# A change to a kernel

A Trainium2 kernel in raw Bass. Each change is traced through the code before it is run; then its result is given, and at the end why.

## The kernel

This version passes the check below. Parts that the changes do not touch are left out, as marked.

~~~python
from contextlib import ExitStack
import concourse.bass as bass
from concourse import mybir
F32 = mybir.dt.float32
F32R = mybir.dt.float32r
BF16 = mybir.dt.bfloat16
I32 = mybir.dt.int32
ALU = mybir.AluOpType
ACT = mybir.ActivationFunctionType
AX = mybir.AxisListType
P = 128
BANK = 512
EPS = 1e-6
class Lane:
    def __init__(self, engine, sem):
        self.engine, self.sem, self.count, self.passed = engine, sem, 0, {}
    def wait(self, *after):
        for sem, value in marks(after):
# ... lines 19 to 21 left out
    def do(self, emit, *after):
        self.wait(*after)
        self.count += 1
        emit(self.engine).then_inc(self.sem, 1)
        return (self.sem, self.count)
    def dma(self, port, out, in_, *after):
        self.wait(*after)
        port.count += 16
        self.engine.dma_start(out, in_).then_inc(port.sem, 16)
        return (port.sem, port.count)
# ... lines 32 to 42 left out
class Slot:
    def __init__(self, view, port=None):
        self.view, self.port, self.freed = view, port, []
class Ring:
    def __init__(self, slots):
        self.slots, self.next = slots, 0
    def take(self):
        slot = self.slots[self.next % len(self.slots)]
        self.next += 1
        return slot
    def skip_to_multiple(self, n):
        self.next = -(-self.next // n) * n
def f32(ap):
    return ap.bitcast(F32)
# ... lines 57 to 61 left out
def gemm(out, passes):
    def emit(e):
        for i, (lhsT, rhs) in enumerate(passes):
            last = e.matmul(out, lhsT, rhs, start=(i == 0), stop=(i == len(passes) - 1))
        return last
    return emit
def xattn_block(nc, dims, ins, const, out):
    B, T, D, E, M, NH, I = (dims[k] for k in ("B", "T", "D", "E", "M", "NH", "I"))
    HD, CC = D // NH, E
    CHD = CC // NH
    DT, TT, ET, MT = D // P, T // P, E // P, M // P
    assert T == BANK and D == BANK and M == 2 * BANK and HD == 32 and CHD == 16
    GH = P // HD
    L0_SCALE, SELF_SCALE, CROSS_SCALE = D ** -0.5, HD ** -0.5, CHD ** -0.5
    top = ExitStack()
    def sem(name):
        return top.enter_context(nc.semaphore(name))
# ... lines 79 to 82 left out
    sp = Lane(nc.sync, sem("sp_done"))
    all_ports = []
    def on_pool(emit, *after):
        return pool.do(emit, *after, (pool.sem, pool.count) if pool.count else None)
    def port(name):
        all_ports.append(Port(sem(name)))
        return all_ports[-1]
    def alloc(ctx, name, shape, dt=F32):
        return ctx.enter_context(nc.sbuf_tensor(name, shape, dt))
    def ring(ctx, name, n, shape, dt=F32, dma=False):
        return Ring([Slot(alloc(ctx, f"{name}{i}", shape, dt), port(f"{name}{i}_dma") if dma else None)
                     for i in range(n)])
    def pair(ctx, name, shape):
        return alloc(ctx, name + "_hi", shape, F32R), alloc(ctx, name + "_lo", shape, F32R)
# ... lines 97 to 104 left out
    def split(src, hi, lo, *after, copier=None):
        if copier is None:
            m_hi = act.do(lambda e: e.activation(hi, src, ACT.Copy), *after)
        else:
            m_hi = copier(hi, src, *after)
        m_lo = dve.do(lambda e: e.tensor_tensor(lo, src, f32(hi), ALU.subtract), *after, m_hi)
        return [m_hi, m_lo]
    hT = alloc(top, "hT", [P, B, DT, T])
# ... lines 113 to 121 left out
    VEXP, LEXP = 0, 1
    c_port = port("const_dma")
    for dst, src in ((ident[:, :], const["ident"]), (mean_w[:, :], const["mean_w"]),
# ... lines 125 to 129 left out
        consts = sp.dma(c_port, dst, src)
    eps_set = dve.do(lambda e: e.memset(eps_col[:, :], EPS))
    self_qk = nc.dram_tensor("self_qk", [B, 2, DT, 2, P, T], F32, kind="Internal").ap()
    self_v = nc.dram_tensor("self_v", [B, TT, P, D], F32, kind="Internal").ap()
    cross_k = nc.dram_tensor("cross_k", [B, ET, 2, P, M], F32, kind="Internal").ap()
    cross_v = nc.dram_tensor("cross_v", [B, MT, P, CC], F32, kind="Internal").ap()
    cross_q = nc.dram_tensor("cross_q", [B, ET, 2, P, T], F32, kind="Internal").ap()
    def norm_buffers(ctx, name, n=1, squares=2):
        return {"sq": ring(ctx, name + "_sq", squares, [P, T]), "rstd": ring(ctx, name + "_rstd", n, [P, T])}
    def square_sum(src, buf, *after):
        total = buf["rstd"].take()
        for t in range(DT):
            dst = buf["sq"].take() if t else total
            m = act.do(lambda e: e.activation(dst.view[:, :], src[:, t, :], ACT.Square), *after, dst.freed)
            if t == 0:
                added = m
            else:
                added = dve.do(lambda e: e.tensor_tensor(total.view[:, :], total.view[:, :], dst.view[:, :],
                                                         ALU.add), m, added)
                dst.freed = [added]
        return total, added
    def norm_rstd(total, ready, banks):
        bank = banks.take()
        m = pe.do(gemm(bank.view, [(mean_w[:, :], total.view[:, :])]), ready, bank.freed, consts)
        m = act.do(lambda e: e.activation(total.view[:, :], bank.view, ACT.Sqrt, bias=eps_col[:, 0:1]), m, eps_set)
        bank.freed = [m]
        return total, dve.do(lambda e: e.reciprocal(total.view[:, :], total.view[:, :]), m)
    def scaled(dst, src, norm, t, r, *after):
# ... lines 158 to 163 stand in the diff
            s = staging.take()
            rows, src = source(i)
            m = sp.dma(s.port, s.view[0:rows, 0:width], src, s.freed)
            raw = s.view[0:rows, 0:width]
            ms = split(raw, w[0][0:rows, i, 0:width], w[1][0:rows, i, 0:width], m)
            s.freed = ms
            out.append(ms)
        return out
    def pick(dst, mask, kl, ml, kv, mv, *after):
        m = act.do(lambda e: e.activation(dst, kl.view, ACT.Copy), ml, *after)
        kl.freed = [m]
        m = dve.do(lambda e: e.copy_predicated(dst, mask.bitcast(mybir.dt.uint16), kv.view), m, mv)
        kv.freed = [m]
        return m
    def bank_ring(first, n, width=1):
        return Ring([Slot(psum[:, first + i * width:first + (i + 1) * width, :] if width > 1 else psum[:, first + i, :])
# ... lines 180 to 182 left out
    every = slice(None)
    until_b = top.enter_context(ExitStack())
    cos = alloc(until_b, "cos", [P, T])
    sin = alloc(until_b, "sin", [P, T])
    turn_r = alloc(until_b, "turn_r", [P, P], F32R)
    is_v_row = alloc(until_b, "is_v_row", [P, B * TT, 1], BF16)
    with ExitStack() as ph:
        wm = pair(ph, "wm", [P, DT, E])
        wmT = pair(ph, "wmT", [P, ET, D])
        wgT = pair(ph, "wgT", [P, DT, D])
        wc = pair(ph, "wc", [P, ET, D])
        ckv = pair(ph, "ckv", [P, ET, 2 * CC])
        banks = bank_ring(0, 8)
        def load_x(b):
            h_ready[b] = sp.dma(port(f"x{b}_dma"), hT[:, b, :, :], ins["xT"][b].rearrange("(t p) n -> p t n", p=P))
        load_x(0)
        with ExitStack() as setup:
# ... lines 200 to 225 left out
            m1 = dve.do(lambda e: e.memset(picked[:, VEXP, :, T - 1:T], 0.0))
            m2 = dve.do(lambda e: e.tensor_tensor(picked[:, VEXP, :, 0:T - 1], types_f[:, :, 0:T - 1],
# ... lines 228 to 233 left out
            cols = ins["mask_cols"].rearrange("p (b t) -> p b t", b=B)
# ... lines 235 to 238 left out
            m1 = dve.do(lambda e: e.tensor_scalar(f1[:, :, :], this[:, :, :], 1.0, None, ALU.is_equal), ma)
            m2 = dve.do(lambda e: e.tensor_scalar(f2[:, :, :], following[:, :, :], 1.0, None, ALU.is_equal), mb, mc)
# ... lines 241 to 272 left out
        probs = ring(ph, "probs", 1, [P, M])
# ... lines 274 to 280 left out
        ready = {}
# ... lines 282 to 284 left out
        def take_memT(b):
            ready["memT"] = []
            for f in range(ET):
                for half in range(2):
                    s = mem_in.take()
                    cols = slice(half * T, (half + 1) * T)
# ... lines 291 to 293 left out
        def take_mem(b):
            ready["mem"] = []
            for quarter in range(4):
                s = mem_in.take()
                tiles = slice(quarter * MT // 4, (quarter + 1) * MT // 4)
                src = ins["ctx"][b].rearrange("(t p) e -> p t e", p=P)[:, tiles, :]
# ... lines 300 to 310 left out
        def cross_keys(b, i, half):
            cols = slice(half * BANK, (half + 1) * BANK)
# ... lines 313 to 327 left out
        def scores(qt):
            banks.skip_to_multiple(2)
            at = banks.next % 8
# ... lines 331 to 336 left out
            st, p = stat.take(), probs.take()
# ... lines 338 to 348 left out
        def turn_probs(qt, p, ready_p):
            out = []
            for half in range(2):
                k = banks.take()
                def emit(e):
                    for j in range(4):
                        at = (4 * half + j) * P
                        last = e.transpose(k.view[:, j * P:(j + 1) * P], p.view[:, at:at + P], ident[:, :])
                    return last
                turned = pe.do(emit, ready_p, k.freed)
                dst = slice(4 * half, 4 * half + 4), slice(qt * P, (qt + 1) * P)
# ... lines 360 to 369 left out
        for b in range(B):
# ... lines 371 to 393 left out
            for i in range(ET):
                k = banks.take()
                m = pe.do(gemm(k.view, products([(T_(mem, every, t, slice(i * P, i * P + P)),
                                                  T_(probsT, every, t, every)) for t in range(MT)])),
                          ready["mem"], free["probsT_in"], k.freed)
                k.freed = split(k.view, qT[0][:, i, :], qT[1][:, i, :], m, scored)
                a_ready += [k.freed]
            free["probsT"] = free["mem"] = [m]
            for f in range(DT):
                fcols = slice(f * P, (f + 1) * P)
                kz, kc = banks.take(), banks.take()
# ... lines 405 to 409 left out
                m = dve.do(lambda e: e.tensor_tensor(g.view[:, :], kz.view, zx[:, f, :], ALU.add),
                           mz, ready["zx"], g.freed)
# ... lines 412 to 417 left out
                h_ready[b] = dve.do(lambda e: e.tensor_tensor(hT[:, b, f, :], hT[:, b, f, :], g.view[:, :],
                                                              ALU.add), m, h_ready[b])
                g.freed = [h_ready[b]]
            free["qT"] = [mc]
            def finish_norm(b, total, m):
                r, m = norm_rstd(total, m, banks)
                for f in range(DT):
                    h_ready[b] = scaled(hT[:, b, f, :], hT[:, b, f, :], 0, f, r, m)
                r.freed = [h_ready[b]]
            rms = (b, *square_sum(hT[:, b, :, :], nb, h_ready[b]))
        finish_norm(*rms)
        barrier()
    with ExitStack() as ph:
        W3 = 3 * D
        wv = pair(ph, "wv_qkv", [P, DT, W3])
        wl = pair(ph, "wl_qkv", [P, DT, W3])
# ... lines 434 to 440 stand in the diff
        prod = ring(ph, "prod", 1, [P, T])
        qk_out = Ring([Slot(pair(ph, f"qk{i}", [P, T]), port(f"qk{i}_dma")) for i in range(2)])
        v_out = ring(ph, "sv_out", 1, [P, D], dma=True)
        w_ready = {}
        def load_part(part):
            cols = slice(part * D, (part + 1) * D)
            for x, w, name in ((LEXP, wl, "l_qkv"), (VEXP, wv, "v_qkv")):
                w_ready[x, part] = []
                for t in range(DT):
                    s = staging.take()
                    m = sp.dma(s.port, s.view[:, :], ins[name][t * P:(t + 1) * P, cols], s.freed)
                    s.freed = split(s.view[:, :], w[0][:, t, cols], w[1][:, t, cols], m)
                    w_ready[x, part] += [s.freed]
# ... lines 454 to 466 stand in the diff
            for expert, w in ((LEXP, wl), (VEXP, wv)):
                k = banks.take()
                pairs = [(T_(w, every, t, wcols), T_(x.view, every, t, xcols)) for t in range(DT)]
                m = pe.do(gemm(k.view, products([(c, a) for a, c in pairs] if rows else pairs)),
                          x.ready, w_ready[expert, part], k.freed)
                out.append((k, m))
            return out
        def rotate(b, part, f, s, hl, ms):
            kr = banks.take()
            mr = pe.do(gemm(kr.view, [(turn_r[:, :], hl.view[1][:, :]), (turn_r[:, :], hl.view[0][:, :])]),
                       ms, kr.freed)
            hl.freed = [mr]
            p = prod.take()
            m1 = dve.do(lambda e: e.tensor_tensor(s.view[:, :], s.view[:, :], cos[:, :], ALU.mult), ms)
            m2 = dve.do(lambda e: e.tensor_tensor(p.view[:, :], kr.view, sin[:, :], ALU.mult), mr, p.freed)
            kr.freed = [m2]
            m = on_pool(lambda e: e.tensor_tensor(s.view[:, :], s.view[:, :], p.view[:, :], ALU.add), m1, m2)
            p.freed = [m]
            o = qk_out.take()
            s.freed = split(s.view[:, :], o.view[0][:, :], o.view[1][:, :], m, o.freed)
            sp.dma(o.port, self_qk[b, part, f, 0, :, :], f32(o.view[0][:, :]), s.freed)
            o.freed = [sp.dma(o.port, self_qk[b, part, f, 1, :, :], f32(o.view[1][:, :]))]
# ... lines 489 to 491 left out
        for b in range(B):
            for i in range(2 * DT):
                part, f = divmod(i, DT)
                (kl, ml), (kv, mv) = expert_banks(x, slice(part * D + f * P, part * D + (f + 1) * P), every, part,
# ... lines 496 to 498 left out
                s = raw.take()
                m = pick(s.view[:, :], picked[:, VEXP, b, :], kl, ml, kv, mv, s.freed)
                hl = raw_hl.take()
                turning = (b, part, f, s, hl, split(s.view[:, :], hl.view[0][:, :], hl.view[1][:, :], m, hl.freed))
                if b == 0 and i in (1, 4):
                    load_part(1 + i // 4)
                if b + 1 < B and i == 4:
                    following_x = normed(b + 1)
            for t in range(TT):
                (kl, ml), (kv, mv) = expert_banks(x, slice(2 * D, W3), slice(t * P, (t + 1) * P), 2, True)
                if t == 0:
                    rotate(*turning)
                    turning = None
                s = v_out.take()
                mask = is_v_row[:, b * TT + t, :].to_broadcast([P, D])
                m = pick(s.view[:, :], mask, kl, ml, kv, mv, s.freed)
                s.freed = [sp.dma(s.port, self_v[b, t, :, :], s.view[:, :], m)]
            x.freed = [mv]
            x = following_x
# ... lines 518 to 526 stand in the diff
            st = stage[g]
            h, c = divmod(unit, chunks)
            s = score_sets.take()
            m = pe.do(set_views["row"](s, st, h, row_blocks[c]), st["loaded"], s.freed)
            s.freed = [dve.do(lambda e: e.tensor_reduce(
                st["max"].view[:, h * TT + col:h * TT + col + 1], view, AX.X, ALU.max), m, st["max"].freed)
                for col, view in set_views["maxima"](s, row_blocks[c])]
            st["maxed"] += s.freed
        def maxima_to_rows(g):
            st = stage[g]
            k = misc.take()
            n = G * TT
            m = pe.do(lambda e: e.transpose(k.view[0:n, 0:P], st["max"].view[:, 0:n], ident[:, :]),
                      st["maxed"], k.freed)
            st["max"].freed = [m]
            neg = bufs["neg"].take()
            m1 = dve.do(lambda e: e.tensor_scalar(neg.view[0][0:n, :], k.view[0:n, 0:P], -1.0, None, ALU.mult),
                        m, neg.freed)
            m2 = dve.do(lambda e: e.scalar_tensor_tensor(out=neg.view[1][0:n, :], in0=k.view[0:n, 0:P], scalar=-1.0,
                                                         in1=f32(neg.view[0][0:n, :]), op0=ALU.mult,
                                                         op1=ALU.subtract), m1)
            k.freed = [m1, m2]
            for part in range(2):
                row = f32(st["q"].view[neg_rows + part:neg_rows + part + 1, :, :]).rearrange(
                    "o h (t n) -> o (h t) n", n=P)
                st["neg_in"] = sp.dma(neg.port, row, f32(neg.view[part][0:n, :]), m1, m2)
            neg.freed = [st["neg_in"]]
        def exps(g, unit):
            st = stage[g]
            h, c = divmod(unit, chunks)
# ... lines 557 to 567 stand in the diff
            first = h % heads_per_out == 0 and c == 0
            last = h % heads_per_out == heads_per_out - 1 and c == chunks - 1
            if first:
                st["acc"] = accs.take()
# ... lines 572 to 597 stand in the diff
                yield
            m = dve.do(lambda e: e.tensor_tensor(ctx.view[:, :], ctx.view[:, :], sums.view[:, :], ALU.mult), ms)
            sums.freed = [m]
            yield from finish(n, ctx, m)
        def start(g):
# ... lines 603 to 610 stand in the diff
            turning, due = due, []
            while rows_done < min(groups * units, rows_by(n)):
                rows_of(*divmod(rows_done, units))
                rows_done += 1
                if rows_done % units == 0:
                    (due if rows_done > n + units else turning).append(rows_done // units - 1)
# ... lines 617 to 622 stand in the diff
                done, at, *operands = waiting.pop(0)
                m = values(done, at, *operands)
                if at == units - 1:
                    stage[done]["v_done"](m)
                for tasks in (side, closing):
                    for task in tasks[:1]:
                        if next(task, "over") == "over":
                            tasks.remove(task)
        drain(closing)
        drain(side)
    def drain(tasks):
        while tasks:
            for _ in tasks.pop(0):
                pass
    def stack(ctx, name, width, n_rows):
        return alloc(ctx, name, [n_rows, 4, width], F32R)
    with ExitStack() as ph:
        NEG = 3 * HD
        wdv, wdl = pair(ph, "wdv", [P, DT, D]), pair(ph, "wdl", [P, DT, D])
        q_ring = Ring([Slot(stack(ph, f"sq{i}", T, P)) for i in range(3)])
        k_ring = Ring([Slot(stack(ph, f"sk{i}", T, P)) for i in range(3)])
        for r_, n_ in ((q_ring, "sq"), (k_ring, "sk")):
            for i, s in enumerate(r_.slots):
                s.ports = [port(f"{n_}{i}_{j}_dma") for j in range(3)]
        VW = 2 * HD
        VEND = TT * NH * VW
        v_ring = ring(ph, "sv", 2, [P, VEND + VW])
        v_rows = ring(ph, "sv_rows", 1, [P, D], dma=True)
        bufs = {"max": ring(ph, "smax", 3, [P, 4 * TT]),
                "neg": Ring([Slot(pair(ph, f"sneg{i}", [4 * TT, P]), port(f"sneg{i}_dma")) for i in range(2)]),
                "probs": ring(ph, "sprobs", 3, [P, 1280]),
                "sums": ring(ph, "ssums", 2, [P, T]), "ctx": ring(ph, "sctx", 2, [P, T])}
        xs = pair(ph, "cx", [P, DT, T])
        xe = ring(ph, "cxe", 2, [P, T], dma=True)
        for s in k_ring.slots:
# ... lines 658 to 660 left out
        for vs in v_ring.slots:
# ... lines 662 to 667 left out
        state = {}
        def load_group(g):
            b, f = divmod(g, DT)
            q, k = q_ring.take(), k_ring.take()
            ms = []
            for s, part, order in ((q, 0, (0, 1, 0)), (k, 1, (0, 0, 1))):
                for j, hl in enumerate(order):
                    src = self_qk[b, part, f, hl, :, :].rearrange("(h r) t -> r h t", h=GH)
                    ms.append(sp.dma(s.ports[j], f32(s.view[j * HD:(j + 1) * HD, :, :]), src, s.freed))
            def v_lhs(h, t):
                head = f * GH + h
                at = (t * NH + head) * VW
                return vs.view[:, at:at + P]
            def v_done(m):
                if f == DT - 1:
                    vs.freed = [m]
            vs, v_ready = values_of(b, f)
            return {"q": q, "k": k, "loaded": ms, "v_lhs": v_lhs, "v_ready": v_ready, "v_done": v_done}
        def values_of(b, f):
            if f == 0:
                vs = v_ring.take()
                vms = []
                for t in range(TT):
                    r_ = v_rows.take()
                    m = sp.dma(r_.port, r_.view[:, :], self_v[b, t, :, :], r_.freed)
                    dst = vs.view[:, t * NH * VW:(t + 1) * NH * VW].rearrange("p (h w) -> p h w", w=VW)[:, :, 0:HD]
                    src = r_.view[:, :].rearrange("p (h w) -> p h w", w=HD)
                    vms.append(on_pool(lambda e, dst=dst, src=src: e.tensor_copy(dst, src), m, vs.freed))
                    r_.freed = vms[-1:]
                state["v"] = vs, vms
            return state["v"]
        def flat(s):
            return s.view.rearrange("p a n -> p (a n)")
        def row_scores(s, st, h, blocks):
            def emit(e):
                for i in blocks:
                    n = P * (i + 1)
                    at = at_of[n]
# ... lines 706 to 708 left out
                    last = e.matmul(o[:, at + n - P:at + n], ident16[:, :], causal[:, 0, :], start=False, stop=True,
                                    skip_group_check=True)
                return last
            return emit
        def col_scores(s, st, h, blocks):
            def emit(e):
                for j in blocks:
                    n = T - P * j
                    at = at_of[n]
# ... lines 718 to 720 left out
                    last = e.matmul(o[:, at:at + P], ident16[:, :], causal[:, 1, :], start=False, stop=True,
                                    skip_group_check=True)
# ... lines 723 to 728 left out
        def pv_blocks(blocks):
            return [(j, slice(j * P, T), slice(at_of[T - j * P], at_of[T - j * P] + T - j * P)) for j in blocks]
        xs_free, xs_ready, side = [], {}, []
        def finish(n, ctx, m):
            b, f = divmod(n, DT)
            yield
            if f == 0:
                drain(side)
            ctx.freed = split(ctx.view[:, :], xs[0][:, f, :], xs[1][:, f, :], m, xs_free)
            xs_ready.setdefault(b, []).append(ctx.freed)
            if f == DT - 1:
                side.append(dense(b))
        def dense(b):
            for f in range(DT):
                yield
                both = []
                for w, w_ready in ((wdl, wdl_ready), (wdv, wdv_ready)):
                    k = outs.take()
                    pairs = [(T_(w, every, t, slice(f * P, (f + 1) * P)), T_(xs, every, t, every)) for t in range(DT)]
                    both.append((k, pe.do(gemm(k.view, products(pairs)), xs_ready[b], w_ready, k.freed)))
# ... lines 749 to 751 left out
                h_ready[b] = dve.do(lambda e: e.tensor_tensor(hT[:, b, f, :], hT[:, b, f, :], s.view[:, :], ALU.add),
                                    m, h_ready[b])
                s.freed = [h_ready[b]]
            xs_free[:] = [mv]
        attention(B * DT, GH, sets, outs, outs, bufs, load_group, [range(TT)], [range(TT)],
                  SELF_SCALE, views, NEG, pv_blocks, 1, finish, side, lag=2, group_slots=3,
                  rows_by=lambda n: n + GH + 3)
        barrier()
    with ExitStack() as ph:
        wcq = pair(ph, "wcq", [P, DT, CC])
        staging = ring(ph, "cq_stage", 4, [P, CC], dma=True)
        nb = norm_buffers(ph, "n2", n=B)
        tmp = ring(ph, "cn_tmp", 2, [P, T])
        cns = Ring([Slot(pair(ph, f"cn{i}", [P, DT, T])) for i in range(2)])
        q_out = Ring([Slot(pair(ph, f"cq{i}", [P, T]), port(f"cq{i}_dma")) for i in range(2)])
# ... lines 767 to 781 stand in the diff
                                                  T_(cn.view, every, t, every)) for t in range(DT)])),
                          ms, wcq_ready, k.freed)
                s = q_out.take()
                k.freed = split(k.view, s.view[0][:, :], s.view[1][:, :], m, s.freed)
                sp.dma(s.port, cross_q[b, i, 0, :, :], f32(s.view[0][:, :]), k.freed)
                s.freed = [sp.dma(s.port, cross_q[b, i, 1, :, :], f32(s.view[1][:, :]))]
            cn.freed = [m]
        barrier()
    with ExitStack() as ph:
        NEG = 4 * CHD + 32
        wcd = pair(ph, "wcd", [P, ET, D])
        q_ring = Ring([Slot(stack(ph, f"xq{i}", T, P)) for i in range(2)])
        k_ring = Ring([Slot(stack(ph, f"xk{i}", M, P)) for i in range(2)])
# ... lines 795 to 820 stand in the diff
        GPT = P // (4 * CHD)
        state = {}
        def load_group(g):
            b, i = divmod(g, NH // 4)
            f, part0 = i // GPT, (i % GPT) * 4 * CHD
            q, k = q_ring.take(), k_ring.take()
            ms = []
            for s, dram, order in ((q, cross_q, (0, 1, 0, 1)), (k, cross_k, (0, 0, 1, 1))):
# ... lines 829 to 857 stand in the diff
                for half in range(2):
                    last = e.matmul(s.view[:, half, :], st["q"].view[0:NEG, h, i * P:(i + 1) * P],
                                    st["k"].view[0:NEG, h, half * BANK:(half + 1) * BANK], start=True, stop=True)
                return last
            return emit
        def col_scores(s, st, h, blocks):
            def emit(e):
                for n, j in enumerate(blocks):
                    last = e.matmul(s.view[:, n, :], st["k"].view[0:NEG + 2, h, j * P:(j + 1) * P],
                                    st["q"].view[0:NEG + 2, h, :], start=True, stop=True)
                return last
            return emit
        views = {"row": row_scores, "col": col_scores,
                 "maxima": lambda s, blocks: [(blocks[0], s.view.rearrange("p a n -> p (a n)"))],
                 "used": lambda s: s.view.rearrange("p a n -> p (a n)")}
        def pv_blocks(blocks):
            return [(j, slice(0, T), slice(n * BANK, (n + 1) * BANK)) for n, j in enumerate(blocks)]
        side, cs_free, cs_ready = [], [], {}
        def finish(n, ctx, m):
            b, f = divmod(n, ET)
            yield
            if f == 0:
                drain(side)
            ctx.freed = split(ctx.view[:, :], cs[0][:, f, :], cs[1][:, f, :], m, cs_free)
            cs_ready.setdefault(b, []).append(ctx.freed)
            if f == ET - 1:
                side.append(dense(b))
        def dense(b):
            for f in range(DT):
                yield
                k = outs.take()
                m = pe.do(gemm(k.view, products([(T_(wcd, every, t, slice(f * P, f * P + P)), T_(cs, every, t, every))
                                                 for t in range(ET)])), cs_ready[b], wcd_ready, k.freed)
                h_ready[b] = dve.do(lambda e: e.tensor_tensor(hT[:, b, f, :], hT[:, b, f, :], k.view, ALU.add),
                                    m, h_ready[b])
                k.freed = [h_ready[b]]
            cs_free[:] = [m]
        def rows_by(n):
            g, unit = divmod(n, 4 * TT)
# ... lines 897 to 903 stand in the diff
        xn = pair(ph, "mn", [P, B * DT, T])
        tmp = ring(ph, "mtmp", 2, [P, T])
        nb = norm_buffers(ph, "n3", 1)
        up_w = Ring([Slot(pair(ph, f"up_w{i}", [P, 4 * DT, P])) for i in range(2)])
        down_w = Ring([Slot(pair(ph, f"down_w{i}", [P, 2, D])) for i in range(2)])
        up_stage = ring(ph, "up_stage", 2, [P, DT, P], dma=True)
        down_stage = ring(ph, "down_stage", 1, [P, D], dma=True)
        act_buf = ring(ph, "silu", 2, [P, T])
        hid = Ring([Slot([pair(ph, f"hid{i}_{x}", [P, T]) for x in "vl"]) for i in range(2)])
# ... lines 913 to 928 stand in the diff
            ums, dms = [], []
            for j, name in enumerate(("v_gate", "v_up", "l_gate", "l_up")):
                s = up_stage.take()
                m = sp.dma(s.port, s.view[:, :, 0:n],
                           ins[name].rearrange("(t p) i -> p t i", p=P)[:, :, i * P:i * P + n], s.freed)
                s.freed = split(s.view[:, :, 0:n], u.view[0][:, j * DT:(j + 1) * DT, 0:n],
                                u.view[1][:, j * DT:(j + 1) * DT, 0:n], m, u.freed)
                ums += [s.freed]
            for x, name in enumerate(("v_down", "l_down")):
                s = down_stage.take()
                m = sp.dma(s.port, s.view[0:n, :], ins[name][i * P:i * P + n, :], s.freed)
                s.freed = split(s.view[0:n, :], d.view[0][0:n, x, :], d.view[1][0:n, x, :], m, d.freed)
                dms += [s.freed]
            return n, u, d, ums, dms
        def hidden(b, tile):
            n, u, d, ums, dms = tile
            hd = hid.take()
            ready = []
            for x in (VEXP, LEXP):
                kg, ku = gu_banks.take(), gu_banks.take()
                done = []
                for j, k in ((2 * x, kg), (2 * x + 1, ku)):
                    done.append(pe.do(gemm(k.view[0:n, :], products(
                        [(T_(u.view, every, j * DT + t, slice(0, n)), T_(xn, every, b * DT + t, every))
                         for t in range(DT)])), xn_ready[b], ums, k.freed))
# ... lines 954 to 962 left out
                a.freed = split(a.view[0:n, :], hd.view[x][0][0:n, :], hd.view[x][1][0:n, :], m, hd.freed)
                ready += [a.freed]
            u.freed = done
            return hd, ready
        def down(b, tile, hd, ready):
            n, u, d, ums, dms = tile
            for f in range(DT):
                k = o_banks.take()
                m = pe.do(gemm(k.view, products(
                    [((d.view[0][0:n, x, f * P:(f + 1) * P], d.view[1][0:n, x, f * P:(f + 1) * P]),
                      (hd.view[x][0][0:n, :], hd.view[x][1][0:n, :])) for x in (VEXP, LEXP)])),
                    ready, dms, k.freed)
                h_ready[b] = dve.do(lambda e, f=f, k=k, b=b: e.tensor_tensor(hT[:, b, f, :], hT[:, b, f, :], k.view,
                                                                             ALU.add), m, h_ready[b])
                k.freed = [h_ready[b]]
            hd.freed = [m]
            d.freed = [m]
        def write_out(b):
# ... lines 981 to 990 stand in the diff
                        write_out(pend[0])
                pend = now
                if b == 1 and i + 1 < IT:
                    following = load_tile(i + 1)
            tile = following
        down(*pend)
        write_out(B - 1)
        sp.wait(stores)
    top.close()
_NAMES = {"ctx": "ctx_1024", "pos": "pos_1xS", "mask": "mask_BxS_ik0"}
_NAMES.update({n: "L0_xattn_" + n for n in ("W_mem", "W_gate", "b_gate", "norm_w")})
# ... lines 1002 to 1005 left out
def constants(T, D, NH):
    import numpy as np
    HD = D // NH
# ... lines 1009 to 1016 left out
    at = np.arange(P)
    low = np.where(at[None, :] > at[:, None], -1e38, 0.0)
    return {
        "ident": np.eye(P, dtype=np.float32), "mean_w": np.full((P, P), 1.0 / D, np.float32),
        "causal": np.stack([low, low.T], axis=1).astype(np.float32),
        "rope": rope, "turn": turn,
        "row_no": (np.arange(T // P)[None, :] * P + at[:, None]).astype(np.float32),
    }
def kernel(**inputs):
# ... lines 1026 to 1038 left out
    B, D, T = arrays["xT"].shape
    M, E = arrays["ctx"].shape[1:]
    dims = dict(B=B, T=T, D=D, E=E, M=M, NH=16, I=arrays["v_gate"].shape[1])
    for views, of, suffix in ((ins, dict(arrays), "_dram"), (const, constants(T, D, dims["NH"]), "_const")):
        for name, a in of.items():
            arrays.pop(name, None)
            arrays[name + suffix] = a
            views[name] = nc.dram_tensor(name + suffix, a.shape, mybir.dt.from_np(a.dtype),
# ... lines 1047 to 1051 left out
~~~

## The check

Each version is built for the chip and then run in the instruction-level simulator with its race detector on. The run must end, and the outputs must be finite and agree with the reference within bounds. A version can fail by a data race, a semaphore race, a deadlock, NaN or inf, wrong values, a read of memory that it has not written, or a refusal by the build. The simulator fills memory that was never written with NaN and refuses most reads of bytes that still belong to an earlier tile.

## Change 1, to the kernel above

~~~diff
--- before.py
+++ after.py
@@ -158,6 +158,21 @@
         return dve.do(lambda e: e.scalar_tensor_tensor(out=dst, in0=src, scalar=norm_ws[:, norm, t:t + 1],
                                                        in1=r.view[:, :], op0=ALU.mult, op1=ALU.mult),
                       *after, consts)
+    def normalised(jobs, tmp, r, rm):
+        out, pending = [], []
+        def low(s, lo, hi, m, m_hi):
+            s.freed = [dve.do(lambda e: e.tensor_tensor(lo, s.view[:, :], f32(hi), ALU.subtract), m, m_hi)]
+            out.append([m_hi, s.freed])
+        for src, norm, t, hi, lo, after in jobs:
+            s = tmp.take()
+            m = scaled(s.view[:, :], src, norm, t, r, rm, s.freed)
+            m_hi = act.do(lambda e: e.activation(hi, s.view[:, :], ACT.Copy), m, after)
+            pending.append((s, lo, hi, [m, after], m_hi))
+            r.freed = [m]
+            if len(pending) > 1:
+                low(*pending.pop(0))
+        low(*pending.pop(0))
+        return out
     def load_split(w, n, source, staging, width):
         out = []
         for i in range(n):
@@ -434,7 +449,7 @@
         staging = ring(ph, "qkv_stage", 2, [P, D], dma=True)
         banks = bank_ring(0, 8)
         xs = Ring([Slot(pair(ph, f"xn{i}", [P, DT, T])) for i in range(2)])
-        tmp = ring(ph, "xn_tmp", 1, [P, T])
+        tmp = ring(ph, "xn_tmp", 2, [P, T])
         nb = norm_buffers(ph, "n1", squares=1)
         raw = ring(ph, "raw", 2, [P, T])
         raw_hl = Ring([Slot(pair(ph, "raw_hl", [P, T]))])
@@ -454,13 +469,8 @@
         def normed(b):
             r, rm = norm_rstd(*square_sum(hT[:, b, :, :], nb, h_ready[b]), banks)
             x = xs.take()
-            x.ready = []
-            for t in range(DT):
-                s = tmp.take()
-                m = scaled(s.view[:, :], hT[:, b, t, :], 1, t, r, rm, s.freed)
-                s.freed = split(s.view[:, :], x.view[0][:, t, :], x.view[1][:, t, :], m, x.freed)
-                x.ready += [s.freed]
-            r.freed = [m]
+            x.ready = normalised([(hT[:, b, t, :], 1, t, x.view[0][:, t, :], x.view[1][:, t, :], x.freed)
+                                  for t in range(DT)], tmp, r, rm)
             return x
         def expert_banks(x, wcols, xcols, part, rows):
             out = []
@@ -518,9 +528,11 @@
         barrier()
     until_b.close()
     def attention(groups, G, score_sets, accs, misc, bufs, load_group, row_blocks, col_blocks, scale,
-                  set_views, neg_rows, pv_blocks, heads_per_out, finish, side, lag, group_slots, rows_by):
+                  set_views, neg_rows, pv_blocks, heads_per_out, finish, side, lag, group_slots, rows_by,
+                  split_probs=None):
         stage = {}
         closing = []
+        unsplit = []
         chunks = len(col_blocks)
         units = G * chunks
         def rows_of(g, unit):
@@ -557,11 +569,26 @@
             s = score_sets.take()
             m = pe.do(set_views["col"](s, st, h, col_blocks[c]), st["neg_in"], s.freed)
             p = bufs["probs"].take()
+            ready = []
+            if split_probs:
+                hl = bufs["probs_hl"].take()
+                ready = [act.do(lambda e: e.activation(hl.view[0][:, :], set_views["used"](s), ACT.Exp, scale=scale),
+                                m, hl.freed)]
             s.freed = [act.do(lambda e: e.activation(p.view[:, :], set_views["used"](s), ACT.Exp, scale=scale),
                               m, p.freed)]
             if unit == units - 1:
                 st["q"].freed = st["k"].freed = [m]
+            if split_probs:
+                unsplit.append((p, hl, ready, s.freed))
+                return hl, ready
             return p, s.freed
+        def low_probs(p, hl, ready, exped):
+            parts = []
+            for cols, put in ((slice(0, split_probs), dve.do), (slice(split_probs, None), on_pool)):
+                parts.append(put(lambda e: e.tensor_tensor(hl.view[1][:, cols], p.view[:, cols],
+                                                           f32(hl.view[0][:, cols]), ALU.subtract), ready, exped))
+            p.freed = parts
+            ready.extend(parts)
         def values(g, unit, p, ready):
             st = stage[g]
             h, c = divmod(unit, chunks)
@@ -572,26 +599,39 @@
             acc = st["acc"]
             parts = list(pv_blocks(col_blocks[c]))
             def emit(e):
+                whole = p.view[::-1] if split_probs else [p.view]
                 for n, (block, cols, pcols) in enumerate(parts):
-                    x = e.matmul(acc.view[:, cols], st["v_lhs"](h, block), p.view[:, pcols],
-                                 start=first and n == 0, stop=last and n == len(parts) - 1, skip_group_check=True)
+                    for part, probs in enumerate(whole):
+                        x = e.matmul(acc.view[:, cols], st["v_lhs"](h, block), probs[:, pcols],
+                                     start=first and n == part == 0,
+                                     stop=last and n == len(parts) - 1 and part == len(whole) - 1,
+                                     skip_group_check=True)
                 return x
             m = pe.do(emit, ready, st["v_ready"], acc.freed if first else None)
             p.freed = [m]
             if last:
+                at = 64 if split_probs else 32
                 n = (g * G + h) // heads_per_out
                 rows = slice(32 * (n % 4), 32 * (n % 4) + 32)
                 if n % 4 == 0:
-                    stage["o"] = bufs["ctx"].take(), bufs["sums"].take(), []
-                ctx, sums, ms = stage["o"]
+                    low = bufs["low"].take() if split_probs else None
+                    stage["o"] = bufs["ctx"].take(), bufs["sums"].take(), low, []
+                ctx, sums, low, ms = stage["o"]
                 m1 = act.do(lambda e: e.activation(ctx.view[rows, :], acc.view[0:32, :], ACT.Copy), m, ctx.freed)
-                m2 = dve.do(lambda e: e.tensor_copy(sums.view[rows, :], acc.view[32:64, :]), m, sums.freed)
+                m2 = dve.do(lambda e: e.tensor_copy(sums.view[rows, :], acc.view[at:at + 32, :]), m, sums.freed)
                 acc.freed = [m1, m2]
-                ms += [m1, m2]
+                if low:
+                    acc.freed += [act.do(lambda e: e.activation(low.view[rows, :], acc.view[32:64, :], ACT.Copy),
+                                         m, low.freed)]
+                ms += acc.freed
                 if n % 4 == 3:
-                    closing.append(close(n // 4, ctx, sums, ms))
+                    closing.append(close(n // 4, ctx, sums, low, ms))
             return m
-        def close(n, ctx, sums, ms):
+        def close(n, ctx, sums, low, ms):
+            if low:
+                yield
+                ms = [dve.do(lambda e: e.tensor_tensor(ctx.view[:, :], ctx.view[:, :], low.view[:, :], ALU.add), ms)]
+                low.freed = ms
             for half in range(2):
                 cols = slice(half * T // 2, (half + 1) * T // 2)
                 ms = [dve.do(lambda e: e.reciprocal(sums.view[:, cols], sums.view[:, cols]), ms)]
@@ -603,8 +643,11 @@
             stage[g] = load_group(g)
             stage[g]["max"] = bufs["max"].take()
             stage[g]["maxed"] = []
+            if "spread" in stage[g]:
+                closing.append(stage[g]["spread"])
         for g in range(min(groups, group_slots)):
             start(g)
+        drain(closing)
         rows_done, due, waiting = 0, [], []
         for n in range(groups * units):
             g, unit = divmod(n, units)
@@ -617,6 +660,8 @@
             for ready_group in turning:
                 maxima_to_rows(ready_group)
             waiting.append((g, unit, *exps(g, unit)))
+            while len(unsplit) > (n < groups * units - 1):
+                low_probs(*unsplit.pop(0))
             if unit == units - 1 and g + group_slots < groups:
                 start(g + group_slots)
             while len(waiting) > lag or (waiting and n == groups * units - 1):
@@ -767,15 +812,11 @@
         banks = bank_ring(0, 8)
         wcq_ready = load_split(wcq, DT, lambda i: (P, ins["cq_w"][i * P:(i + 1) * P, :]), staging, CC)
         sums = [square_sum(hT[:, b, :, :], nb, h_ready[b]) for b in range(B)]
+        rstds = [norm_rstd(*sums[b], banks) for b in range(B)]
         for b in range(B):
-            r, rm = norm_rstd(*sums[b], banks)
             cn = cns.take()
-            ms = []
-            for t in range(DT):
-                s = tmp.take()
-                m = scaled(s.view[:, :], hT[:, b, t, :], 2, t, r, rm, s.freed)
-                s.freed = split(s.view[:, :], cn.view[0][:, t, :], cn.view[1][:, t, :], m, cn.freed)
-                ms += [s.freed]
+            ms = normalised([(hT[:, b, t, :], 2, t, cn.view[0][:, t, :], cn.view[1][:, t, :], cn.freed)
+                             for t in range(DT)], tmp, *rstds[b])
             for i in range(ET):
                 k = banks.take()
                 m = pe.do(gemm(k.view, products([(T_(wcq, every, t, slice(i * P, i * P + P)),
@@ -795,26 +836,28 @@
         for r_, n_ in ((q_ring, "xq"), (k_ring, "xk")):
             for i, s in enumerate(r_.slots):
                 s.ports = [port(f"{n_}{i}_{j}_dma") for j in range(4)]
-        VW = 4 * CHD
-        VEND = MT * NH * VW
-        v_ring = ring(ph, "xv", 2, [P, VEND + VW])
-        v_rows = ring(ph, "xv_rows", 2, [P, CC], dma=True)
+        VW = 6 * CHD
+        VEND = MT * 4 * VW
+        v_ring = Ring([Slot(alloc(ph, f"xv{i}", [P, VEND + 2 * CHD], F32R)) for i in range(3)])
+        v_rows = ring(ph, "xv_rows", 2, [P, MT, 4 * CHD], dma=True)
         bufs = {"max": ring(ph, "xmax", 2, [P, 4 * TT]),
                 "neg": Ring([Slot(pair(ph, f"xneg{i}", [4 * TT, P]), port(f"xneg{i}_dma")) for i in range(2)]),
-                "probs": ring(ph, "xprobs", 5, [P, 1024]),
-                "sums": ring(ph, "xsums", 1, [P, T]), "ctx": ring(ph, "xctx", 2, [P, T])}
+                "probs": ring(ph, "xprobs", 2, [P, 1024]),
+                "probs_hl": Ring([Slot(pair(ph, f"xprobs_hl{i}", [P, 1024])) for i in range(3)]),
+                "sums": ring(ph, "xsums", 1, [P, T]), "low": ring(ph, "xlow", 1, [P, T]),
+                "ctx": ring(ph, "xctx", 2, [P, T])}
         cs = pair(ph, "cctx", [P, ET, T])
         staging = ring(ph, "cd_stage", 2, [P, D], dma=True)
-        for s in k_ring.slots:
-            z = on_pool(lambda e, s=s: e.memset(f32(s.view[64:96, :, :]), 0.0))
-            s.freed = [z, on_pool(lambda e, s=s: e.memset(f32(s.view[96:P, :, :]), 1.0))]
-        for s in q_ring.slots:
-            s.freed = [on_pool(lambda e, s=s: e.memset(f32(s.view[64:P, :, :]), 0.0))]
-        for vs in v_ring.slots:
-            z = on_pool(lambda e: e.memset(vs.view[:, :], 0.0))
-            pairs = vs.view[:, 0:VEND].rearrange("p (h o w) -> p h o w", o=2, w=VW)
-            vs.freed = [on_pool(lambda e: e.memset(pairs[:, :, o, (2 + o) * CHD:(3 + o) * CHD], 1.0), z)
-                        for o in range(2)]
+        for k, q, put in ((k_ring.slots[0], q_ring.slots[0], dve.do), (k_ring.slots[1], q_ring.slots[1], on_pool)):
+            k.pads = [put(lambda e: e.memset(f32(k.view[64:96, :, :]), 0.0)),
+                      put(lambda e: e.memset(f32(k.view[96:P, :, :]), 1.0))]
+            q.pads = [put(lambda e: e.memset(f32(q.view[64:P, :, :]), 0.0))]
+        for n, vs in enumerate(v_ring.slots):
+            put = on_pool if n else dve.do
+            z = put(lambda e: e.memset(f32(vs.view[:, :]), 0.0))
+            vs.freed = [put(lambda e: e.memset(f32(vs.view[:, 0:VEND]).rearrange(
+                "p (n w) -> p n w", w=2 * VW)[:, :, o * VW + (4 + o) * CHD:o * VW + (5 + o) * CHD], 1.0), z)
+                for o in range(2)]
         wcd_ready = load_split(wcd, ET, lambda i: (P, ins["cdense_w"][i * P:(i + 1) * P, :]), staging, D)
         sets = bank_ring(0, 3, 2)
         accs, outs = bank_ring(6, 1), bank_ring(7, 1)
@@ -829,29 +872,28 @@
                 for j, hl in enumerate(order):
                     src = dram[b, f, hl, part0:part0 + 4 * CHD, :].rearrange("(h r) t -> r h t", h=4)
                     ms.append(sp.dma(s.ports[j], f32(s.view[j * CHD:(j + 1) * CHD, :, :]), src, s.freed))
+            vs, v_ready = v_ring.take(), []
+            r_ = v_rows.take()
+            m_in = sp.dma(r_.port, r_.view[:, :, :], cross_v[b, :, :, i * 4 * CHD:(i + 1) * 4 * CHD].rearrange(
+                "t p w -> p t w"), r_.freed)
+            def spread():
+                yield
+                yield
+                for a in range(4):
+                    at = a * VW + a % 2 * CHD
+                    hi, lo = (vs.view[:, 0:VEND].rearrange("p (t n) -> p t n", t=MT)[
+                        :, :, at + k * 2 * CHD:at + k * 2 * CHD + CHD] for k in range(2))
+                    raw = r_.view[:, :, a * CHD:(a + 1) * CHD]
+                    m = on_pool(lambda e: e.tensor_copy(hi, raw), m_in, vs.freed)
+                    v_ready.append(on_pool(lambda e: e.tensor_tensor(lo, raw, f32(hi), ALU.subtract), m))
+                r_.freed = v_ready[-1:]
             def v_lhs(h, t):
-                at = (t * NH + i * 4 + h) * VW
+                at = (t * 4 + h) * VW
                 return vs.view[:, at:at + P]
             def v_done(m):
-                if i == NH // 4 - 1:
-                    vs.freed = [m]
-            vs, v_ready = values_of(b, i)
-            return {"q": q, "k": k, "loaded": ms, "v_lhs": v_lhs, "v_ready": v_ready, "v_done": v_done}
-        def values_of(b, i):
-            if i == 0:
-                vs = v_ring.take()
-                vms = []
-                for t in range(MT):
-                    r_ = v_rows.take()
-                    m = sp.dma(r_.port, r_.view[:, :], cross_v[b, t, :, :], r_.freed)
-                    for o in range(2):
-                        dst = vs.view[:, t * NH * VW:(t + 1) * NH * VW].rearrange("p (h o w) -> p h o w", o=2, w=VW)[
-                            :, :, o, o * CHD:(o + 1) * CHD]
-                        src = r_.view[:, :].rearrange("p (h o w) -> p h o w", o=2, w=CHD)[:, :, o, :]
-                        vms.append(on_pool(lambda e, dst=dst, src=src: e.tensor_copy(dst, src), m, vs.freed))
-                    r_.freed = vms[-2:]
-                state["v"] = vs, vms
-            return state["v"]
+                vs.freed = [m]
+            return {"q": q, "k": k, "loaded": ms + q.pads + k.pads, "v_lhs": v_lhs, "v_ready": v_ready,
+                    "v_done": v_done, "spread": spread()}
         def row_scores(s, st, h, blocks):
             (i,) = blocks
             def emit(e):
@@ -897,7 +939,8 @@
             return 4 * TT * (g + 1) + min(4 * TT, -(-(unit + 1) * 4 * TT // (4 * TT - 2)))
         attention(B * NH // 4, 4, sets, accs, outs, bufs, load_group, [(i,) for i in range(TT)],
                   [(2 * j, 2 * j + 1) for j in range(MT // 2)], CROSS_SCALE, views,
-                  NEG, pv_blocks, 2, finish, side, lag=3, group_slots=2, rows_by=rows_by)
+                  NEG, pv_blocks, 2, finish, side, lag=2, group_slots=2, rows_by=rows_by,
+                  split_probs=384)
         barrier()
     with ExitStack() as ph:
         IT = -(-I // P)
@@ -913,16 +956,10 @@
         gu_banks = bank_ring(0, 4)
         o_banks = bank_ring(4, 4)
         xn_ready = []
-        for b in range(B):
+        def take_norm(b):
             r, rm = norm_rstd(*square_sum(hT[:, b, :, :], nb, h_ready[b]), gu_banks)
-            ms = []
-            for t in range(DT):
-                s = tmp.take()
-                m = scaled(s.view[:, :], hT[:, b, t, :], 3, t, r, rm, s.freed)
-                s.freed = split(s.view[:, :], xn[0][:, b * DT + t, :], xn[1][:, b * DT + t, :], m)
-                ms += [m, s.freed]
-            r.freed = [m]
-            xn_ready.append(ms)
+            xn_ready.append(normalised([(hT[:, b, t, :], 3, t, xn[0][:, b * DT + t, :], xn[1][:, b * DT + t, :], None)
+                                        for t in range(DT)], tmp, r, rm))
         def load_tile(i):
             n = min(P, I - i * P)
             u, d = up_w.take(), down_w.take()
@@ -981,10 +1018,14 @@
             stores.append(sp.dma(port(f"out{b}_dma"), out[b].rearrange("(t p) n -> p t n", p=P), hT[:, b, :, :],
                                  h_ready[b]))
         pend = None
+        take_norm(0)
         tile = load_tile(0)
+        take_norm(1)
         for i in range(IT):
             for b in range(B):
                 now = (b, tile, *hidden(b, tile))
+                if i == 0 and b + 2 < B:
+                    take_norm(b + 2)
                 if pend:
                     down(*pend)
                     if i == IT - 1 and b > 0:
~~~

### Trace

1. Hunks in order.
 - `normalised` added; it uses `tmp`, `r`, act and dve.
 - `xn_tmp` goes from 1 to 2 slots; `normed` calls `normalised`.
 - `attention` gains `split_probs`, `unsplit`, `low_probs`, `probs_hl`, `low`, a `spread` generator and `drain(closing)`.
 - Cross-q phase: all `norm_rstd` calls come first, with `n2` n=B.
 - Cross attention: `VW` = 96, `v_ring` of 3 F32R slots, `v_rows` [P, MT, 64], new pads, `lag=2`, `probs` 2, `probs_hl` 3, `low` 1.
 - MLP: `take_norm` is interleaved with `load_tile` and `hidden`.

2. `normalised`, DT=4, tmp of 2 slots. t=0 takes slot 0, t=1 takes slot 1, then `low` of t=0 sets slot 0 `freed`. t=2 takes slot 0 with that mark. After t=3, `low` of t=2 has run and one entry is pending, which the last `low` takes. Does freeing only on the dve subtraction cover the act read of `s.view`? The subtraction waits `m_hi`, which is that act read, so yes. `after` is passed as a list or None inside `[m, after]`; `marks` is left out, but existing calls already nest lists and None (`*after, (..) if .. else None`, `s.freed` lists). `lo` writes wait `[m, after]`, so the old readers are done. `r.freed=[m]` is the last scaled op; earlier ones are earlier on dve, and the counter completes in order.

3. Closures: `low` emits immediately because `do` calls `emit(self.engine)` at once. So late binding in `low_probs`, `spread` and the pads loops is harmless.

4. Cross-q phase: `rstds` needs B total slots; `n2` has n=B. Banks: 8 in the ring, B taken, each freed by Sqrt. `tmp` has 2 slots. `cn.freed` is the last matmul of the user two earlier. `r.freed` is set on the AP inside `rstds[b]`, which unpacks as (total, m), matching `r, rm`.

5. Does the space fit in the cross attention phase? M=1024, T=512, D=512. E: CC=E, NH=16, CHD=16, so E=256, ET=2, MT=8. Per partition in bytes:
 - wcd pair 2·2·512·4=8192.
 - xq 2·(4·512·4)=16384; xk 2·(4·1024·4)=32768.
 - xv: VEND=8·4·96=3072, +32=3104, ·4=12416, ·3=37248.
 - v_rows 2·8·64·4=4096.
 - max 2·16·4=128; neg 2·2·128·4=2048.
 - probs 2·4096=8192; probs_hl 3·8192=24576.
 - sums 2048, low 2048, ctx 4096.
 - cs 2·2·512·4=8192; staging 4096.
 Sum: 154112. Old: xv was 2·(8·16·64+64)·4=66048, v_rows 2048, probs 20480; 88576 against the new 76160 for xv, v_rows, probs, probs_hl and low. The phase shrinks, so space closes.
 The qkv phase grows by 2048 for `xn_tmp`. Its sum: wv and wl pairs 4·(4·1536·4)=98304; staging 4096; xs 2·2·8192=32768; tmp 4096; nb 4096; raw 4096; raw_hl 4096; prod 2048; qk 8192; v_out 2048: 163840. Top holds hT at B·8192, plus cos, sin, turn_r at 4608, picked and others. With B=4: 32768, giving 201216 before `picked`, which indexes [.., 2 experts, B, T]; its declaration is left out. At uint16 that is up to 8192, reaching 209408; the limit is about 208 KiB=212992. B and the dtypes are not printed; with B=2 it is far below. The total cannot be formed exactly.

6. V layout. `v_lhs`: at=(t·4+h)·96, 128 columns; the last is 31·96=2976+128=3104, the exact slot size. For even head a: hi at a·96, lo at a·96+32, ones at 64..80 (o=0: (4+0)·16). Odd a: hi at +16, lo at +48, ones at +80 (o=1: o·VW+80). So acc rows 0:32 hold hi by head parity, 32:64 lo, 64:96 sums; the copy uses at=64. Columns 96..128 belong to the next head and land in rows 96:128, unused. Each head's unwritten halves are zero from the memset, e.g. columns 16..32. The ones view: w=192, 16 groups over 3072, correct.
 `hi` slice: `at + k*32` over n=384, maximum 3·96+16+32+16=352. Shapes [P,8,16] match `raw`.

7. F32R operands: v slots are memset through f32 bitcasts, while hi is written by pool `tensor_copy` as F32R, lo by `tensor_tensor`. Zeros and ones are exact in any rounding, and k/q pads already used the bitcast form. Matmul mixes F32R `v_lhs` with `probs` hl F32R; both sides F32R. Do values need four products? (hi+lo of v in separate rows)×(probs hi, lo) gives all, added by `low`. The sums row: ones × both parts. Correct.

8. Matmul flags: `first and n == part == 0` is true for block 0, part 0 only. `p.view[::-1]` on a tuple pair gives (lo, hi). `pair` returns a tuple, so slicing works. `p` here is `hl`, returned by `exps`; `p.freed=[m]` frees hl. Self attention passes None, `whole=[p.view]`, and `probs[:, pcols]` works on the tensor.

9. Readiness: `ready` is the list returned by `exps`, stored in `waiting`, and extended in place by `low_probs` later. Order: at n=0, append; `while len(unsplit) > True` leaves one. n=1: low_probs(0). n=2: low_probs(1), waiting 3 > 2, so values(0) with ready complete. At the last n, `len>0` drains all, before values. Unpacking `(g, unit, *exps)` keeps the list object. Good. hl ring of 3: exps(3) takes hl0, freed by values(0) at n=2. probs of 2: exps(2) takes slot 0 whose freed comes from low_probs(0) at n=1. Good. The lo writer waits the hi Exp, which waited `hl.freed`, closing that WAR. Within one `low_probs`, dve covers 0:384 and pool 384:1024, disjoint. `ready, exped` is passed before `extend`; parts do not enter it. score-set `s.freed` is the second Exp; the first precedes it on act, and the in-order count covers it.

10. Spread timing: `start(0)`, `start(1)` append spreads; `drain(closing)` runs both. `drain` is defined later in the enclosing function but called after definition. In self attention closing is empty. Later: units=4 heads·4 chunks=16. start(g+2) at unit 15 of g, n=16g+15; values of group g+2 begin 16 trips later. Spread needs next() calls: two yields then the body, 3 steps, one per trip when at the head. A close ahead of it: yields 1 + 2 halves + finish, so roughly 6; closes occur when n%4==3, heads 8, every 2 groups. Around 10 trips at worst, below 18. v_ready is a list captured at load, extended then.

11. Does `vs.freed` behave? Slots 3, group g+2 takes the slot of g-1. At start(g+2), n=16g+15, values(g-1, last) ran at n=16g+1 and set `vs.freed`. Spread reads it later, fine. `v_done` is called at unit 15. The row slots: 2; group g+2 takes g's `v_rows`, whose `r_.freed` was set by spread(g), run earlier. Group 0 and 1 have their spreads drained before. Good. `v_done` for g rewrites its own slot's freed, not one in use by g+3: start(g+3) at n=16(g+1)+15, values(g) done at 16g+17. Fine.
 First use: `vs.freed` covers both memset marks, and the ones wait z; hi on pool waits them. Dve slot 0 ones are waited too.

12. Pads: `q.pads` and `k.pads` join `loaded`. The DMA writes rows 0..63 only; pads cover 64:128. But `neg_rows` is NEG=96: the neg rows land at q rows 96, 97 over the q pad zeros. Formerly the pad was in `s.freed`, which the loading DMA waited on. `maxima_to_rows` DMA waits only `m1, m2`. m1 comes from `pe` m, which waits `st["maxed"]`, from row-score matmuls that waited `st["loaded"]`, including pads. So ordered transitively: pad → pe → dve → dma. Row scores read 0:96; col reads 0:98. k rows 96,97 are ones. Good.
 A later group: the neg DMA over the old rows waits through loaded, whose `s.freed` is the last col matmul. Fine.
 Port increments: q ports are separate and each waits its own mark. But do old phase buffers overlap? `barrier()` precedes.
 Does `k.pads` on slots need `s.freed` initially? `[]`, and the DMA rows are disjoint.
 Memset on DVE at partition 64 with 32 and 64 rows, legal start quadrants as before on pool.

13. `low` operand: act copies acc[32:64] into `rows`; act read plus dve read of the single acc bank 6. For the acc bank, act m1 and dve m2 both wait only `m`: `acc.freed=[m1, m2]` in the passing kernel too, ACT and DVE on one bank; rows 0:32 against 64:96, different quadrants. The new low copy reads quadrant 1, m2 quadrant 2. The Trainium skill's PSUM page says different quadrants of one bank may be accessed together. Closed. `low.freed` initially [] on the slot; next group's take is after close, two groups apart: values for head n%4==0 follow 2 units later at least. close(low add) needs to have been run before the next n%4==0 copy, which comes a full head pair later, 8 trips. `low` is taken at first last-of-pair; next at 8 trips after close append. If closing holds a spread (3 steps) ahead, the low add occurs 5 trips in. `ctx` has 2 slots, `sums` has 1: sums.freed needs 4 steps of close plus 3 = 7 or so.

14. Sums count exactly. Pair-last occurs at units 7 and 15 of each group; n%4 cycles over 2 groups: n%4==3 at unit 15 of odd g, processed at trip 16g+17. Spread(g+2) was appended at trip 16g+15, stepped at trips 16g+15 (values run each trip), 16, 17: done at its third step. Then close: yields 1 (low), halves. The next `sums.take` is at values unit 7 of g+1, trip 16g+25. From 16g+17 (spread's third step, since append precedes the task step) to 24: steps at 18..24, 7 of them. Step 1 hits the low yield; 2: add and half 0 to its yield; 3: half 1; 4: the multiply with `sums.freed`. `close` yields once per half. Done by 21. Good, and `task[:1]` handles one at a time.

15. Flags of `if low:`: Slot has no `__len__`, truthy. `acc.freed` list shared with `ms`: `ms += acc.freed` copies. Fine. `ms` being `ready` of the add waits all eight-plus copies.

16. MLP: `take_norm(b)` uses gu_banks (4 in ring) with `bank.freed`. `hidden(b)` at i=0 reads `xn_ready[b]`: 0,1 present, b+2 appended at trip b. `square_sum` of hT[b+2] runs before any `down` of b+2; `down(b)` writes only hT[b]. take_norm(1) before hidden. take_norm(1) requires B≥2; `if b == 1` existing code assumes it. WAR: down(b) writes hT[b] on dve, while act Square of hT[b] read earlier: `down` matmul depends on `hidden`, which waits xn_ready, which follows the norm chain, which follows Square of all t. Scaled reads are on dve, earlier and in the chain. Closed. up/down staging is unaffected. `n3` n=1 ring: `r.freed` is set, and `total` as activation Square waits `dst.freed`, where `dst` is total for t=0. Good.
 `xn_ready` entries are now `[m_hi, s.freed]` lists; fine.

17. HWDGE: the v_rows DMA with "t p w -> p t w", 64-element runs, 3 dims each side; legal and well below descriptor limits. cross_v is written two phases earlier, before barriers; the column slice i·64..+64 matches heads 4i..4i+3 of 16.

18. Build rule for F32R: `low_probs` and the `spread` write F32R lo via subtraction, as `split` does; pool `tensor_tensor` output F32R is new, but GpSimd touches SBUF only. `hi` rounding on the pool copy must match F32R rounding; if the pool did not round, the product would lose low bits by the PE's own rounding, a small error. Nothing printed makes it illegal. on_pool waits the previous pool op, so the chain is serialised.

19. Weighing: no fault survives. The riskiest access is the lo probs read in `values`, closed by `ready.extend(parts)` running before `values` at lag 2. Residual doubts are space in the qkv phase and the pool F32R output. The forecast is a pass.

Verdict before the run: it passes the check (chance of passing: 80 in 100).

### Result

The version passed the check.

## Why change 1 passed

A near version failed with a data race:

~~~text
RaceCondition: Single-core race (core 0)
WRITE(xv_rows0) without proper synchronization with prior op WRITE(xv_rows0) that updates xv_rows0_dma to 16, but this WRITE only waited on xv_rows0_dma >= 0. Both are SDMA packets (numbered per (queue, engine) ring, over the whole run, in the order their producers registered them): prior is packets on HWDGE queue of SP (qSPDynamicHW) engines 0,1,2,3,4,5,6,7,8,9,10,11,12,13,14,15 (#418 on engine 0); current is packets on HWDGE queue of SP (qSPDynamicHW) engines 0,1,2,3,4,5,6,7,8,9,10,11,12,13,14,15 (#427 on engine 0): same ring (engine 0), but no packet from #418 up to (not including) #427 car [cut]
[cut]
~~~

From that version to this one:

~~~diff
--- before.py
+++ after.py
@@ -840,5 +840,5 @@
         VEND = MT * 4 * VW
         v_ring = Ring([Slot(alloc(ph, f"xv{i}", [P, VEND + 2 * CHD], F32R)) for i in range(3)])
-        v_rows = ring(ph, "xv_rows", 1, [P, MT, 4 * CHD], dma=True)
+        v_rows = ring(ph, "xv_rows", 2, [P, MT, 4 * CHD], dma=True)
         bufs = {"max": ring(ph, "xmax", 2, [P, 4 * TT]),
                 "neg": Ring([Slot(pair(ph, f"xneg{i}", [4 * TT, P]), port(f"xneg{i}_dma")) for i in range(2)]),
@@ -940,5 +940,5 @@
         attention(B * NH // 4, 4, sets, accs, outs, bufs, load_group, [(i,) for i in range(TT)],
                   [(2 * j, 2 * j + 1) for j in range(MT // 2)], CROSS_SCALE, views,
-                  NEG, pv_blocks, 2, finish, side, lag=3, group_slots=2, rows_by=rows_by,
+                  NEG, pv_blocks, 2, finish, side, lag=2, group_slots=2, rows_by=rows_by,
                   split_probs=384)
         barrier()
~~~

The tightest places are two rings whose slots, in the near version, were taken again before anything had set `freed`.

First, `v_rows`. `load_group` issues the DMA at once, but `r_.freed = v_ready[-1:]` stands inside the generator `spread`, which for groups 0 and 1 runs only at `drain(closing)`. `start(0)` and `start(1)` both come before that drain. With two slots, groups 0 and 1 take different ones. Group g+2 then reuses g's slot after `spread(g)` has set its mark. With one slot, group 1's DMA found `freed` still `[]`. That is the near version's message: a WRITE of `xv_rows0` that "only waited on xv_rows0_dma >= 0" after the prior WRITE that takes it to 16. The Trainium skill's DMA page agrees that two DMAs are not ordered by sharing a queue.

Second, `probs_hl` has three slots. At `lag=2`, `values(0)` runs on trip 2 and sets `p.freed = [m]` before `exps` of trip 3 takes slot 0 again. At `lag=3` trip 3 would take it before `values(0)` is issued, with `freed` empty. The near version carried this too; its message names only the first, and no run shows `lag=3` with two row slots (not run).

The deciding rule comes from the code: a mark guards a slot only if it is set before the next `take` is used.

On a chip. No chip run of this version is shown, and a pass in the simulator leaves that open.

The trace in hindsight. Step 11 decided it ("Group 0 and 1 have their spreads drained before"), and step 9 closed the `probs_hl` ring with the right trips. Step 4 says `r.freed` is set on "the AP inside `rstds[b]`", but `norm_rstd` returns `total`, a `Slot`, which changes nothing in the outcome. Step 10 is false: "values of group g+2 begin 16 trips later"; from trip 16g+15 the first `exps` is 17 later (16g+32) and the first `values` 19 later (16g+34), so the margin is larger. Step 17's "two phases earlier" is likely false: `ckv` is allocated in the first phase, four before, though the `cross_v` writer is left out. Step 5 guessed B and the type of `picked`; step 18 had no rule for Pool output in F32R. The pass settles the build and simulator side of these.

To carry over. When a slot's `freed` is set in a deferred generator or a lagged stage, count how many `take` calls are issued before it is set, the start-up ones included, and compare that with the ring's slots.
